# A change to a kernel

A Trainium2 kernel in Tile for eight cores. Each change is traced through the code before it is run; then its result is given, and at the end why.

## The inputs

From the reference program:

~~~python
kernel_name = 'mk_seq_preln_d1_jaxref_r2_4bee9c'
~~~

The reference program's inputs, by name, type and shape, before any split over the cores:

~~~text
L0_attn_x: bfloat16 [8, 1024, 512]
L0_attn_in_proj_w: bfloat16 [2048, 512]
L0_attn_conv_w: bfloat16 [1024, 1, 4]
L0_attn_conv_b: bfloat16 [1024]
L0_attn_x_proj_w: bfloat16 [33, 1024]
L0_attn_dt_w: bfloat16 [1024, 1]
L0_attn_dt_b: bfloat16 [1024]
L0_attn_A_log: bfloat16 [16]
L0_attn_D_param: bfloat16 [1024]
L0_attn_out_proj_w: bfloat16 [512, 1024]
L0_ffn_rhs: bfloat16 [512, 512]
~~~

## The kernel

This version passes the check below. Lines that stand in the diff are not repeated here, as marked.

~~~python
from contextlib import ExitStack
from concourse import bass, mybir
from concourse.kernels.custom_comms.mesh import tile_mesh_allgather_device
from concourse.masks import make_identity
# ... lines 5 to 10 stand in the diff
L = 1024
D = 512
DI = 1024
# ... lines 14 to 20 stand in the diff
    nc = tc.nc
    out = outs[0]
    es = ExitStack()
    const = es.enter_context(tc.tile_pool(name="const", bufs=1))
    big = es.enter_context(tc.tile_pool(name="big", bufs=1))
    psum = es.enter_context(tc.tile_pool(name="psum", bufs=4, space=bass.MemoryType.PSUM))
# ... lines 27 to 84 stand in the diff
        if flip[0]:
# ... lines 86 to 284 stand in the diff
            qT = po.tile([128, D], BF16, name="qT")
            nc.scalar.copy(out=qT[:], in_=pt[:, 0:D])
            pa2 = ps()
# ... lines 288 to 298 stand in the diff
~~~

## The check

Each version is built for the chip and then run in the instruction-level simulator with its race detector on. The run must end, and the outputs must be finite and agree with the reference within bounds. A version can fail by a data race, a semaphore race, a deadlock, NaN or inf, wrong values, a read of memory that it has not written, or a refusal by the build. The simulator fills memory that was never written with NaN and refuses most reads of bytes that still belong to an earlier tile. Tile gives a tile its slot at its first write; tiles of one tag take their slots in the order in which the code first writes them, while other ready work may be reordered; a deadlock over slots is found when the kernel is built.

## Change 1, to the kernel above

~~~diff
--- before.py
+++ after.py
@@ -5,6 +5,7 @@
 F32 = mybir.dt.float32
 BF16 = mybir.dt.bfloat16
 FP16 = mybir.dt.float16
+I32 = mybir.dt.int32
 ACT = mybir.ActivationFunctionType
 OP = mybir.AluOpType
 AX = mybir.AxisListType
@@ -14,7 +15,10 @@
 S = 16
 NCH = 8
 CLN = 23.02585092994046
+DEAD = 87.5
 MAGIC = 12582912.0
+RW = 2 * DI + 66
+TS = (16, 32, 64, 128)
 def input_shard_spec():
     return {"L0_attn_x": (("core_a", "core_b", "hbm"), None, None)}
 def kernel(tc, ins, outs):
@@ -27,58 +31,65 @@
     def ps(dtype=F32):
         n = 1024 if dtype == F32 else 2048
         return psum.tile([128, n], dtype, tag="ps", name="ps")
+    x_sb = big.tile([128, NCH, D], BF16, name="x_sb")
+    xv = ins["L0_attn_x"].rearrange("o (c p) d -> p (o c) d", p=128)
+    xcT = big.tile([128, 8, L], BF16, name="xcT")
+    szT = big.tile([128, 8, L], BF16, name="szT")
+    du = big.tile([128, NCH, RW], BF16, name="du")
+    woT = big.tile([128, 8, D], BF16, name="woT")
+    rq = big.tile([128, 4, D], BF16, name="rq")
+    rsb = big.tile([128, D], F32, name="rsb")
+    yT = big.tile([128, 8, L], BF16, name="yT")
+    wraw = du[:].rearrange("p c w -> p (c w)")[:, 0:16 * D].rearrange("p (b d) -> p b d", d=D)
+    xn = szT[:, 0:4, :].rearrange("p a (b d) -> p (a b) d", d=D)
+    win_v = ins["L0_attn_in_proj_w"].rearrange("(b p) c -> p b c", p=128)
+    for q4 in range(4):
+        nc.sync.dma_start(out=x_sb[:, 2 * q4:2 * q4 + 2], in_=xv[:, 2 * q4:2 * q4 + 2])
+    for q4 in range(4):
+        nc.scalar.dma_start(out=wraw[:, 4 * q4:4 * q4 + 4], in_=win_v[:, 4 * q4:4 * q4 + 4])
     ident = const.tile([128, 128], BF16, name="ident")
     make_identity(nc, ident[:])
-    tri_inc = const.tile([128, 128], BF16, name="tri_inc")
-    tri_str = const.tile([128, 128], FP16, name="tri_str")
-    tri_inc16 = const.tile([128, 128], FP16, name="tri_inc16")
-    nc.gpsimd.memset(tri_inc[:], 1.0)
-    nc.gpsimd.affine_select(out=tri_inc[:], in_=tri_inc[:], pattern=[[1, 128]], compare_op=OP.is_ge,
-                            fill=0.0, base=0, channel_multiplier=-1)
-    nc.vector.tensor_copy(out=tri_inc16[:], in_=tri_inc[:])
-    nc.gpsimd.memset(tri_str[:], 1.0)
-    nc.gpsimd.affine_select(out=tri_str[:], in_=tri_str[:], pattern=[[1, 128]], compare_op=OP.is_ge,
-                            fill=0.0, base=-1, channel_multiplier=-1)
+    cb = const.tile([128, 2, 8], BF16, name="cb")
+    convw = const.tile([128, 8, 4], BF16, name="convw")
+    nc.gpsimd.dma_start(out=convw[:], in_=ins["L0_attn_conv_w"].rearrange("(b p) o k -> p b (o k)", p=128))
+    nc.gpsimd.dma_start(out=cb[:, 0, :], in_=ins["L0_attn_conv_b"].rearrange("(b p) -> p b", p=128))
+    nc.gpsimd.dma_start(out=cb[:, 1, :], in_=ins["L0_attn_D_param"].rearrange("(b p) -> p b", p=128))
+    xpraw = const.tile([33, DI], BF16, name="xpraw")
+    nc.sync.dma_start(out=xpraw[:], in_=ins["L0_attn_x_proj_w"][:, :])
+    a_raw = const.tile([128, S], BF16, name="a_raw")
+    nc.sync.dma_start(out=a_raw[:], in_=ins["L0_attn_A_log"][None, :].broadcast_to([128, S]))
+    dtw = const.tile([128, DI], BF16, name="dtw")
+    nc.sync.dma_start(out=dtw[:], in_=ins["L0_attn_dt_w"].rearrange("d o -> o d").broadcast_to([128, DI]))
+    dtb = const.tile([128, DI], BF16, name="dtb")
+    nc.sync.dma_start(out=dtb[:], in_=ins["L0_attn_dt_b"][None, :].broadcast_to([128, DI]))
+    convw_f = const.tile([128, 8, 4], F32, name="convw_f")
+    nc.vector.tensor_copy(out=convw_f[:], in_=convw[:])
+    cbf = const.tile([128, 2, 8], F32, name="cbf")
+    nc.vector.tensor_copy(out=cbf[:], in_=cb[:])
+    cln = const.tile([128, 1], F32, name="cln")
+    nc.vector.memset(cln[:], CLN)
+    tri_inc = const.tile([128, 4, 128], BF16, name="tri_inc")
+    tri_str = const.tile([128, 4, 128], FP16, name="tri_str")
+    tri_i16 = const.tile([128, 128], FP16, name="tri_i16")
+    for tile_, base in ((tri_inc, 0), (tri_str, -1)):
+        nc.gpsimd.memset(tile_[:], 1.0)
+        nc.gpsimd.affine_select(out=tile_[:], in_=tile_[:], pattern=[[0, 4], [1, 128]], compare_op=OP.is_ge,
+                                fill=0.0, base=base, channel_multiplier=-1)
+        for i, T in enumerate(TS[:3]):
+            nc.gpsimd.affine_select(out=tile_[:, i, :], in_=tile_[:, i, :], pattern=[[-T, 128 // T], [0, T]],
+                                    compare_op=OP.is_ge, fill=0.0, base=0, channel_multiplier=1)
+    nc.vector.tensor_copy(out=tri_i16[:], in_=tri_inc[:, 3, :])
     sel127 = const.tile([128, 128], BF16, name="sel127")
     nc.gpsimd.memset(sel127[:], 1.0)
     nc.gpsimd.affine_select(out=sel127[:], in_=sel127[:], pattern=[[0, 128]], compare_op=OP.is_ge,
                             fill=0.0, base=-127, channel_multiplier=1)
-    a_raw = const.tile([128, S], BF16, name="a_raw")
-    nc.sync.dma_start(out=a_raw[:], in_=ins["L0_attn_A_log"][None, :].broadcast_to([128, S]))
-    a_sc = const.tile([128, S], F32, name="a_sc")
-    nc.scalar.activation(a_sc[:], a_raw[:], ACT.Exp)
-    dtw = const.tile([128, DI], BF16, name="dtw")
-    nc.sync.dma_start(out=dtw[:], in_=ins["L0_attn_dt_w"].rearrange("d o -> o d").broadcast_to([128, DI]))
-    dtb = const.tile([128, DI], BF16, name="dtb")
-    nc.sync.dma_start(out=dtb[:], in_=ins["L0_attn_dt_b"][None, :].broadcast_to([128, DI]))
-    convw = const.tile([128, 8, 4], BF16, name="convw")
-    nc.sync.dma_start(out=convw[:], in_=ins["L0_attn_conv_w"].rearrange("(b p) o k -> p b (o k)", p=128))
-    convw_f = const.tile([128, 8, 4], F32, name="convw_f")
-    nc.vector.tensor_copy(out=convw_f[:], in_=convw[:])
-    cb = const.tile([128, 2, 8], BF16, name="cb")
-    nc.sync.dma_start(out=cb[:, 0, :], in_=ins["L0_attn_conv_b"].rearrange("(b p) -> p b", p=128))
-    nc.sync.dma_start(out=cb[:, 1, :], in_=ins["L0_attn_D_param"].rearrange("(b p) -> p b", p=128))
-    cbf = const.tile([128, 2, 8], F32, name="cbf")
-    nc.vector.tensor_copy(out=cbf[:], in_=cb[:])
-    xcT = big.tile([128, 8, L], BF16, name="xcT")
-    szT = big.tile([128, 8, L], BF16, name="szT")
-    x_sb = big.tile([128, NCH, D], BF16, name="x_sb")
-    nc.sync.dma_start(out=x_sb[:], in_=ins["L0_attn_x"].rearrange("o (c p) d -> p (o c) d", p=128))
-    woT = big.tile([128, 8, D], BF16, name="woT")
-    rq = big.tile([128, 4, D], BF16, name="rq")
-    rsb = big.tile([128, D], F32, name="rsb")
-    xp = big.tile([128, NCH, 33], F32, name="xp")
-    delta = big.tile([128, NCH, DI], BF16, name="delta")
-    u = big.tile([128, NCH, DI], BF16, name="u")
-    def transpose_blocks(dst_fn, src_fn, n, k_of):
-        i = 0
-        while i < n:
-            cnt = min(16, n - i)
-            p = ps(BF16)
-            for j in range(cnt):
-                nc.tensor.transpose(p[:, j * 128:(j + 1) * 128], src_fn(i + j), ident[:])
-            dst_fn(i, cnt, p)
-            i += cnt
+    ind = const.tile([128, NCH, 32], FP16, name="ind")
+    nc.gpsimd.memset(ind[:], 0.0)
+    for tl, T in enumerate(TS):
+        for c in range(NCH):
+            nc.vector.memset(ind[0:T, c, tl * 8 + c:tl * 8 + c + 1], 1.0)
+    id32 = const.tile([32, 32], F32, name="id32")
+    nc.vector.tensor_copy(out=id32[:], in_=ident[0:32, 0:32])
     flip = [0]
     def evac(dst, src):
         flip[0] ^= 1
@@ -86,199 +97,309 @@
             nc.vector.tensor_copy(out=dst, in_=src)
         else:
             nc.scalar.copy(out=dst, in_=src)
-    def layernorm_stats(pool, src, n, name):
-        st = pool.tile([128, n, 6], F32, name=name + "st", tag=name + "st")
-        mv = pool.tile([128, n, 2], F32, name=name + "mv", tag=name + "mv")
-        for c in range(n):
-            nc.vector.bn_stats(out=st[:, c, :], in_=src(c))
+    wk = es.enter_context(tc.tile_pool(name="wk", bufs=2))
+    pes = ExitStack()
+    pa = pes.enter_context(tc.tile_pool(name="pa", bufs=1))
+    xnT = pa.tile([128, 4, L], BF16, name="xnT")
+    winT = pa.tile([128, 4, 2 * DI], BF16, name="winT")
+    xpT = pa.tile([128, 8, 33], BF16, name="xpT")
+    diag = pa.tile([128, 8, 4, 128], BF16, name="diag")
+    xi = pa.tile([128, 8, L + 3], BF16, name="xi")
+    st = pa.tile([128, NCH, 6], F32, name="st")
+    mv = pa.tile([128, NCH, 2], F32, name="mv")
+    rs = pa.tile([128, NCH], F32, name="rs")
+    nc.vector.memset(xi[:, :, 0:3], 0.0)
+    def win_transposes(b):
+        p = ps(BF16)
+        for k in range(4):
+            for j in range(4):
+                nc.tensor.transpose(p[:, (k * 4 + j) * 128:(k * 4 + j + 1) * 128], wraw[:, b + j, k * 128:(k + 1) * 128], ident[:])
+        evac(winT[:, :, b * 128:(b + 4) * 128], p[:].rearrange("p (k t) -> p k t", k=4))
+    for g in range(2):
+        cs = slice(4 * g, 4 * g + 4)
+        for c in range(4 * g, 4 * g + 4):
+            nc.vector.bn_stats(out=st[:, c, :], in_=x_sb[:, c, :])
             nc.vector.bn_aggr(out=mv[:, c, :], in_=st[:, c, :])
-        rs = pool.tile([128, n], F32, name=name + "rs", tag=name + "rs")
-        nc.vector.tensor_scalar(out=rs[:], in0=mv[:, :, 1], scalar1=1e-5, scalar2=None, op0=OP.add)
-        nc.scalar.activation(rs[:], rs[:], ACT.Sqrt)
-        nc.vector.reciprocal(out=rs[:], in_=rs[:])
-        return mv, rs
-    with tc.tile_pool(name="pa", bufs=1) as pa:
-        mv, rs = layernorm_stats(pa, lambda c: x_sb[:, c, :], NCH, "ln1")
-        xn = pa.tile([128, NCH, D], BF16, name="xn")
-        for c in range(NCH):
+        nc.vector.tensor_scalar(out=rs[:, cs], in0=mv[:, cs, 1], scalar1=1e-5, scalar2=None, op0=OP.add)
+        nc.scalar.activation(rs[:, cs], rs[:, cs], ACT.Sqrt)
+        nc.vector.reciprocal(out=rs[:, cs], in_=rs[:, cs])
+        for c in range(4 * g, 4 * g + 4):
             nc.vector.tensor_scalar(out=xn[:, c, :], in0=x_sb[:, c, :], scalar1=mv[:, c, 0:1], scalar2=rs[:, c:c + 1],
                                     op0=OP.subtract, op1=OP.mult)
-        xnT = pa.tile([128, 4, L], BF16, name="xnT")
-        for cp in range(0, NCH, 4):
-            p = ps(BF16)
-            for c in range(4):
-                for k in range(4):
-                    nc.tensor.transpose(p[:, (k * 4 + c) * 128:(k * 4 + c + 1) * 128], xn[:, cp + c, k * 128:(k + 1) * 128], ident[:])
-            evac(xnT[:, :, cp * 128:(cp + 4) * 128], p[:].rearrange("p (k t) -> p k t", k=4))
-        winT = pa.tile([128, 4, 2 * DI], BF16, name="winT")
-        wraw = pa.tile([128, 16, D], BF16, name="wraw")
-        nc.sync.dma_start(out=wraw[:, 0:8], in_=ins["L0_attn_in_proj_w"][0:DI, :].rearrange("(b p) c -> p b c", p=128))
-        nc.scalar.dma_start(out=wraw[:, 8:16], in_=ins["L0_attn_in_proj_w"][DI:2 * DI, :].rearrange("(b p) c -> p b c", p=128))
-        for b in range(0, 16, 4):
-            p = ps(BF16)
-            for k in range(4):
-                for j in range(4):
-                    nc.tensor.transpose(p[:, (k * 4 + j) * 128:(k * 4 + j + 1) * 128], wraw[:, b + j, k * 128:(k + 1) * 128], ident[:])
-            evac(winT[:, :, b * 128:(b + 4) * 128], p[:].rearrange("p (k t) -> p k t", k=4))
-        xpraw = pa.tile([33, DI], BF16, name="xpraw")
-        nc.sync.dma_start(out=xpraw[:], in_=ins["L0_attn_x_proj_w"][:, :])
-        xpT = pa.tile([128, 8, 33], BF16, name="xpT")
         p = ps(BF16)
-        for k in range(8):
-            nc.tensor.transpose(p[:, k * 34:k * 34 + 33], xpraw[:, k * 128:(k + 1) * 128], ident[0:33, 0:33])
-        nc.vector.tensor_copy(out=xpT[:], in_=p[:, 0:8 * 34].rearrange("p (k t) -> p k t", t=34)[:, :, 0:33])
-        woraw = pa.tile([128, 4, DI], BF16, name="woraw")
-        nc.scalar.dma_start(out=woraw[:], in_=ins["L0_attn_out_proj_w"].rearrange("(b p) d -> p b d", p=128))
-        for k0 in range(0, 8, 4):
-            p = ps(BF16)
-            for k in range(4):
-                for b in range(4):
-                    nc.tensor.transpose(p[:, (k * 4 + b) * 128:(k * 4 + b + 1) * 128], woraw[:, b, (k0 + k) * 128:(k0 + k + 1) * 128], ident[:])
-            evac(woT[:, k0:k0 + 4, :], p[:].rearrange("p (k t) -> p k t", k=4))
-        rraw = pa.tile([128, 4, D], BF16, name="rraw")
-        nc.scalar.dma_start(out=rraw[:], in_=ins["L0_ffn_rhs"].rearrange("(b p) d -> p b d", p=128))
-        rT = pa.tile([128, 4, D], BF16, name="rT")
-        p = ps(BF16)
-        for n in range(4):
-            for b in range(4):
-                nc.tensor.transpose(p[:, (n * 4 + b) * 128:(n * 4 + b + 1) * 128], rraw[:, b, n * 128:(n + 1) * 128], ident[:])
-        evac(rT[:], p[:].rearrange("p (k t) -> p k t", k=4))
-        rsc = pa.tile([128, 4], F32, name="rsc")
-        nc.vector.tensor_reduce(out=rsc[:], in_=rT[:], axis=AX.X, op=OP.max, apply_absolute_value=True)
-        nc.vector.tensor_scalar(out=rsc[:], in0=rsc[:], scalar1=1e-12, scalar2=1.0 / 127.0, op0=OP.max, op1=OP.mult)
-        rin = pa.tile([128, 4], F32, name="rin")
-        nc.vector.reciprocal(out=rin[:], in_=rsc[:])
-        rqf = pa.tile([128, 4, D], F32, name="rqf")
-        rqT = pa.tile([128, 4, D], BF16, name="rqT")
-        for n in range(4):
-            nc.vector.tensor_scalar(out=rqf[:, n, :], in0=rT[:, n, :], scalar1=rin[:, n:n + 1], scalar2=MAGIC, op0=OP.mult, op1=OP.add)
-            nc.vector.tensor_scalar(out=rqT[:, n, :], in0=rqf[:, n, :], scalar1=-MAGIC, scalar2=None, op0=OP.add)
-        p = ps(BF16)
-        for k in range(4):
-            for n in range(4):
-                nc.tensor.transpose(p[:, (k * 4 + n) * 128:(k * 4 + n + 1) * 128], rqT[:, n, k * 128:(k + 1) * 128], ident[:])
-        evac(rq[:], p[:].rearrange("p (k t) -> p k t", k=4))
-        scr = nc.dram_tensor("rscale_scr", [4, 128], F32)
-        nc.sync.dma_start(out=scr[:, :].rearrange("n p -> p n"), in_=rsc[:])
-        nc.sync.dma_start(out=rsb[:], in_=scr[:, :].rearrange("n p -> (n p)")[None, :].broadcast_to([128, D]))
-        diag = pa.tile([128, 32, 128], BF16, name="diag")
-        for i in range(32):
-            nc.gpsimd.tensor_scalar(out=diag[:, i, :], in0=ident[:], scalar1=convw_f[:, i // 4, i % 4:i % 4 + 1], scalar2=0.0,
-                                    op0=OP.mult, op1=OP.add)
-        xi = pa.tile([128, 8, L + 3], BF16, name="xi")
-        nc.vector.memset(xi[:, :, 0:3], 0.0)
-        for b in range(8):
-            p = ps()
-            for h in range(2):
-                for k in range(4):
-                    nc.tensor.matmul(p[:, h * 512:(h + 1) * 512], winT[:, k, b * 128:(b + 1) * 128], xnT[:, k, h * 512:(h + 1) * 512],
-                                     start=(k == 0), stop=(k == 3))
+        for c in range(4):
+            for k in range(4):
+                nc.tensor.transpose(p[:, (k * 4 + c) * 128:(k * 4 + c + 1) * 128], xn[:, 4 * g + c, k * 128:(k + 1) * 128], ident[:])
+        evac(xnT[:, :, g * 512:(g + 1) * 512], p[:].rearrange("p (k t) -> p k t", k=4))
+        win_transposes(4 * g)
+    p = ps(BF16)
+    for k in range(8):
+        nc.tensor.transpose(p[:, k * 34:k * 34 + 33], xpraw[:, k * 128:(k + 1) * 128], ident[0:33, 0:33])
+    nc.vector.tensor_copy(out=xpT[:], in_=p[:, 0:8 * 34].rearrange("p (k t) -> p k t", t=34)[:, :, 0:33])
+    DVE_CONV = (1, 3, 6)
+    for b in range(8):
+        if b not in DVE_CONV:
+            for t in range(4):
+                nc.gpsimd.tensor_scalar(out=diag[:, b, t, :], in0=ident[:], scalar1=convw_f[:, b, t:t + 1], scalar2=0.0,
+                                        op0=OP.mult, op1=OP.add)
+    dD = const.tile([128, 8, 128], BF16, name="dD")
+    for b in range(8):
+        nc.gpsimd.tensor_scalar(out=dD[:, b, :], in0=ident[:], scalar1=cbf[:, 1, b:b + 1], scalar2=0.0, op0=OP.mult, op1=OP.add)
+    def xi_mm(b):
+        p = ps()
+        for h in range(2):
+            for k in range(4):
+                nc.tensor.matmul(p[:, h * 512:(h + 1) * 512], winT[:, k, b * 128:(b + 1) * 128], xnT[:, k, h * 512:(h + 1) * 512],
+                                 start=(k == 0), stop=(k == 3))
+        if b in DVE_CONV:
+            nc.scalar.copy(out=xi[:, b, 3:], in_=p[:])
+        else:
             evac(xi[:, b, 3:], p[:])
+    def conv(b):
+        if b in DVE_CONV:
+            acc = wk.tile([128, DI], F32, name="zd", tag="zd", bufs=1)
+            nc.vector.tensor_scalar(out=acc[:], in0=xi[:, b, 0:L], scalar1=convw_f[:, b, 0:1], scalar2=None, op0=OP.mult)
+            for t in range(1, 4):
+                nc.vector.scalar_tensor_tensor(out=acc[:], in0=xi[:, b, t:t + L], scalar=convw_f[:, b, t:t + 1], in1=acc[:],
+                                               op0=OP.mult, op1=OP.add)
+            src = acc[:]
+        else:
             p2 = ps()
             for h in range(2):
                 for t in range(4):
-                    nc.tensor.matmul(p2[:, h * 512:(h + 1) * 512], diag[:, b * 4 + t, :], xi[:, b, h * 512 + t:h * 512 + t + 512],
+                    nc.tensor.matmul(p2[:, h * 512:(h + 1) * 512], diag[:, b, t, :], xi[:, b, h * 512 + t:h * 512 + t + 512],
                                      start=(t == 0), stop=(t == 3))
-            nc.scalar.activation(xcT[:, b, :], p2[:], ACT.Silu, bias=cbf[:, 0, b:b + 1])
-        for b in range(8):
-            p = ps()
-            for h in range(2):
-                for k in range(4):
-                    nc.tensor.matmul(p[:, h * 512:(h + 1) * 512], winT[:, k, DI + b * 128:DI + (b + 1) * 128], xnT[:, k, h * 512:(h + 1) * 512],
-                                     start=(k == 0), stop=(k == 3))
-            nc.scalar.activation(szT[:, b, :], p[:], ACT.Silu)
+            src = p2[:]
+        nc.scalar.activation(xcT[:, b, :], src, ACT.Silu, bias=cbf[:, 0, b:b + 1])
+    for b in range(8):
+        xi_mm(b)
+        if b:
+            conv(b - 1)
+        if b == 3:
+            win_transposes(8)
+        if b == 6:
+            win_transposes(12)
+    conv(7)
+    a_sc = const.tile([128, S], F32, name="a_sc")
+    amin = const.tile([128, 1], F32, name="amin")
+    bc = [du[:, c, 2 * DI:RW].bitcast(F32) for c in range(NCH)]
+    for c in range(NCH):
         p = ps()
-        for c in range(NCH):
-            for k in range(8):
-                nc.tensor.matmul(p[:, c * 64:c * 64 + 33], xcT[:, k, c * 128:(c + 1) * 128], xpT[:, k, :], start=(k == 0), stop=(k == 7))
-        nc.vector.tensor_copy(out=xp[:], in_=p[:, 0:512].rearrange("p (c t) -> p c t", t=64)[:, :, 0:33])
-        for c in range(NCH):
-            zd = pa.tile([128, DI], F32, name="zd", bufs=2)
-            nc.vector.scalar_tensor_tensor(out=zd[:], in0=dtw[:], scalar=xp[:, c, 0:1], in1=dtb[:], op0=OP.mult, op1=OP.add)
-            nc.scalar.activation(delta[:, c, :], zd[:], ACT.Softplus)
-            p = ps(BF16)
-            for k in range(8):
-                nc.tensor.transpose(p[:, k * 128:(k + 1) * 128], xcT[:, k, c * 128:(c + 1) * 128], ident[:])
-            nc.vector.tensor_tensor(out=u[:, c, :], in0=p[:, 0:1024], in1=delta[:, c, :], op=OP.mult)
-    ypool = es.enter_context(tc.tile_pool(name="ypool", bufs=1))
-    yT = ypool.tile([128, 8, L], F32, name="yT")
-    for b in range(8):
-        nc.gpsimd.tensor_scalar(out=yT[:, b, :], in0=xcT[:, b, :], scalar1=cbf[:, 1, b:b + 1], scalar2=0.0, op0=OP.mult, op1=OP.add)
-    wes = ExitStack()
-    wk = wes.enter_context(tc.tile_pool(name="wk", bufs=2))
-    def state_pass(s):
+        for k in range(8):
+            nc.tensor.matmul(p[:, 0:33], xcT[:, k, c * 128:(c + 1) * 128], xpT[:, k, :], start=(k == 0), stop=(k == 7))
+        nc.vector.tensor_copy(out=bc[c], in_=p[:, 0:33])
+        zd = wk.tile([128, DI], F32, name="zd", tag="zd", bufs=1)
+        nc.vector.scalar_tensor_tensor(out=zd[:], in0=dtw[:], scalar=bc[c][:, 0:1], in1=dtb[:], op0=OP.mult, op1=OP.add)
+        nc.scalar.activation(du[:, c, 0:DI], zd[:], ACT.Softplus)
+    nc.scalar.activation(a_sc[:], a_raw[:], ACT.Exp)
+    nc.vector.tensor_reduce(out=amin[:], in_=a_sc[:, 1:S], axis=AX.X, op=OP.min)
+    for c in range(NCH):
+        p = ps(BF16)
+        for k in range(8):
+            nc.tensor.transpose(p[:, k * 128:(k + 1) * 128], xcT[:, k, c * 128:(c + 1) * 128], ident[:])
+        nc.vector.tensor_tensor(out=du[:, c, DI:2 * DI], in0=p[:, 0:1024], in1=du[:, c, 0:DI], op=OP.mult)
+    fl = ps()
+    for c in range(NCH):
+        mm = wk.tile([128, DI], FP16, name="m", tag="m")
+        nc.vector.tensor_scalar(out=mm[:], in0=du[:, c, 0:DI], scalar1=amin[:, 0:1], scalar2=CLN, op0=OP.mult, op1=OP.min)
+        for h in range(2):
+            nc.tensor.matmul(fl[0:32, h * 512:(h + 1) * 512], ind[:, c, :], mm[:, h * 512:(h + 1) * 512], start=(c == 0), stop=(c == 7))
+    fmin = const.tile([32, 1], F32, name="fmin")
+    nc.vector.tensor_reduce(out=fmin[:], in_=fl[0:32, :], axis=AX.X, op=OP.min)
+    ft = ps()
+    nc.tensor.matmul(ft[0:1, 0:32], fmin[:], id32[:], start=True, stop=True)
+    fv = const.tile([1, 8], F32, name="fv")
+    nc.vector.tensor_reduce(out=fv[:, 0:1], in_=ft[0:1, 0:8], axis=AX.X, op=OP.min)
+    nc.vector.tensor_reduce(out=fv[:, 1:3], in_=ft[0:1, 8:16].rearrange("p (a b) -> p a b", b=4), axis=AX.X, op=OP.min)
+    nc.vector.tensor_reduce(out=fv[:, 3:7], in_=ft[0:1, 16:24].rearrange("p (a b) -> p a b", b=2), axis=AX.X, op=OP.min)
+    nc.vector.tensor_reduce(out=fv[:, 7:8], in_=ft[0:1, 24:32], axis=AX.X, op=OP.min)
+    fi = const.tile([1, 8], I32, name="fi")
+    nc.vector.tensor_scalar(out=fi[:], in0=fv[:], scalar1=DEAD, scalar2=None, op0=OP.is_ge)
+    def decay(dl, uu, s, tr, use_act):
+        m = wk.tile([128, DI], FP16, name="m", tag="m")
+        nc.vector.tensor_scalar(out=m[:], in0=dl, scalar1=a_sc[:, s:s + 1], scalar2=CLN, op0=OP.mult, op1=OP.min)
+        q = ps()
+        for h in range(2):
+            nc.tensor.matmul(q[:, h * 512:(h + 1) * 512], tri_str[:, tr, :], m[:, h * 512:(h + 1) * 512], start=True, stop=True)
+        P = wk.tile([128, DI], BF16, name="P", tag="P")
+        nc.scalar.activation(P[:], q[:], ACT.Exp, scale=-1.0)
+        R = wk.tile([128, DI], BF16, name="R", tag="R")
+        qc = wk.tile([128, DI], FP16, name="qc", tag="qc")
+        if use_act:
+            nc.scalar.activation(qc[:], q[:], ACT.Relu, scale=-1.0, bias=cln[:, 0:1])
+            nc.scalar.activation(R[:], qc[:], ACT.Exp, scale=-1.0, bias=cln[:, 0:1])
+        else:
+            nc.vector.tensor_scalar(out=qc[:], in0=q[:], scalar1=CLN, scalar2=None, op0=OP.min)
+            nc.scalar.activation(R[:], qc[:], ACT.Exp)
+        V = wk.tile([128, DI], BF16, name="V", tag="V")
+        nc.gpsimd.tensor_tensor(out=V[:], in0=R[:], in1=uu, op=OP.mult)
+        return m, P, V
+    def mix(P, V, b_col, tr):
+        tb = wk.tile([128, 128], BF16, name="tb", tag="tb")
+        nc.gpsimd.tensor_scalar(out=tb[:], in0=tri_inc[:, tr, :], scalar1=b_col, scalar2=0.0, op0=OP.mult, op1=OP.add)
+        w = ps()
+        for h in range(2):
+            nc.tensor.matmul(w[:, h * 512:(h + 1) * 512], tb[:], V[:, h * 512:(h + 1) * 512], start=True, stop=True)
+        X = wk.tile([128, DI], BF16, name="X", tag="X")
+        nc.vector.tensor_tensor(out=X[:], in0=w[:], in1=P[:], op=OP.mult)
+        return X
+    def cdiag(c_col):
+        dc = wk.tile([128, 128], BF16, name="dc", tag="dc")
+        nc.scalar.activation(dc[:], ident[:], ACT.Copy, scale=c_col)
+        return dc
+    def state_pass(s, first):
         hprev = None
         for c in range(NCH):
-            m = wk.tile([128, DI], FP16, name="m")
-            nc.vector.tensor_scalar(out=m[:], in0=delta[:, c, :], scalar1=a_sc[:, s:s + 1], scalar2=CLN, op0=OP.mult, op1=OP.min)
-            tb = wk.tile([128, 128], BF16, name="tb")
-            nc.gpsimd.tensor_scalar(out=tb[:], in0=tri_inc[:], scalar1=xp[:, c, 1 + s:2 + s], scalar2=0.0, op0=OP.mult, op1=OP.add)
-            dc = wk.tile([128, 128], BF16, name="dc")
-            nc.gpsimd.tensor_scalar(out=dc[:], in0=ident[:], scalar1=xp[:, c, 17 + s:18 + s], scalar2=0.0, op0=OP.mult, op1=OP.add)
-            q = ps()
-            for h in range(2):
-                nc.tensor.matmul(q[:, h * 512:(h + 1) * 512], tri_str[:], m[:, h * 512:(h + 1) * 512], start=True, stop=True)
-            P = wk.tile([128, DI], BF16, name="P")
-            nc.scalar.activation(P[:], q[:], ACT.Exp, scale=-1.0)
-            R = wk.tile([128, DI], BF16, name="R")
-            qc = wk.tile([128, DI], FP16, name="qc")
-            nc.vector.tensor_scalar(out=qc[:], in0=q[:], scalar1=CLN, scalar2=None, op0=OP.min)
-            nc.scalar.activation(R[:], qc[:], ACT.Exp)
-            V = wk.tile([128, DI], BF16, name="V")
-            nc.vector.tensor_tensor(out=V[:], in0=R[:], in1=u[:, c, :], op=OP.mult)
-            w = ps()
-            for h in range(2):
-                nc.tensor.matmul(w[:, h * 512:(h + 1) * 512], tb[:], V[:, h * 512:(h + 1) * 512], start=True, stop=True)
-            X = wk.tile([128, DI], BF16, name="X")
-            nc.vector.tensor_tensor(out=X[:], in0=w[:], in1=P[:], op=OP.mult)
-            if hprev is not None:
+            m, P, V = decay(du[:, c, 0:DI], du[:, c, DI:2 * DI], s, 3, False)
+            X = mix(P, V, bc[c][:, 1 + s:2 + s], 3)
+            dc = cdiag(bc[c][:, 17 + s:18 + s])
+            if c:
                 qi = ps()
                 for h in range(2):
-                    nc.tensor.matmul(qi[:, h * 512:(h + 1) * 512], tri_inc16[:], m[:, h * 512:(h + 1) * 512], start=True, stop=True)
-                Ai = wk.tile([128, DI], BF16, name="Ai")
+                    nc.tensor.matmul(qi[:, h * 512:(h + 1) * 512], tri_i16[:], m[:, h * 512:(h + 1) * 512], start=True, stop=True)
+                Ai = wk.tile([128, DI], BF16, name="Ai", tag="Ai")
                 nc.scalar.activation(Ai[:], qi[:], ACT.Exp, scale=-1.0)
                 hb = ps()
                 for h in range(2):
                     nc.tensor.matmul(hb[:, h * 512:(h + 1) * 512], sel127[:], hprev[:, h * 512:(h + 1) * 512], start=True, stop=True)
-                F = wk.tile([128, DI], BF16, name="F")
-                nc.vector.tensor_tensor(out=F[:], in0=hb[:], in1=Ai[:], op=OP.mult)
-                H = wk.tile([128, DI], BF16, name="H")
-                nc.vector.tensor_tensor(out=H[:], in0=X[:], in1=F[:], op=OP.add)
+                nc.vector.tensor_tensor(out=Ai[:], in0=hb[:], in1=Ai[:], op=OP.mult)
+                H = wk.tile([128, DI], BF16, name="H", tag="H")
+                nc.vector.tensor_tensor(out=H[:], in0=X[:], in1=Ai[:], op=OP.add)
             else:
                 H = X
             hprev = H
             y = ps()
             for b in range(8):
-                nc.tensor.matmul(y[:, b * 128:(b + 1) * 128], H[:, b * 128:(b + 1) * 128], dc[:], start=True, stop=True)
-            nc.vector.tensor_tensor(out=yT[:, :, c * 128:(c + 1) * 128], in0=y[:].rearrange("p (b t) -> p b t", b=8),
-                                    in1=yT[:, :, c * 128:(c + 1) * 128], op=OP.add)
-    for s in range(S):
-        state_pass(s)
-    wes.close()
-    with tc.tile_pool(name="post", bufs=2) as po:
-        gT = po.tile([128, 8, L], BF16, name="gT", bufs=1)
-        for b in range(8):
-            nc.vector.tensor_tensor(out=gT[:, b, :], in0=yT[:, b, :], in1=szT[:, b, :], op=OP.mult)
-        res = po.tile([128, NCH, D], BF16, name="res", bufs=1)
-        for c in range(NCH):
+                nc.tensor.matmul(y[:, b * 128:(b + 1) * 128], H[:, b * 128:(b + 1) * 128], dc[:], start=True, stop=not first)
+                if first:
+                    nc.tensor.matmul(y[:, b * 128:(b + 1) * 128], dD[:, b, :], xcT[:, b, c * 128:(c + 1) * 128], start=False, stop=True)
+            yv = yT[:, :, c * 128:(c + 1) * 128]
+            if first:
+                nc.scalar.copy(out=yv, in_=y[:].rearrange("p (b t) -> p b t", b=8))
+            else:
+                nc.vector.tensor_tensor(out=yv, in0=y[:].rearrange("p (b t) -> p b t", b=8), in1=yv, op=OP.add)
+    state_pass(0, True)
+    for b in range(8):
+        p = ps()
+        for h in range(2):
+            for k in range(4):
+                nc.tensor.matmul(p[:, h * 512:(h + 1) * 512], winT[:, k, DI + b * 128:DI + (b + 1) * 128], xnT[:, k, h * 512:(h + 1) * 512],
+                                 start=(k == 0), stop=(k == 3))
+        th = wk.tile([128, L], BF16, name="th", tag="th")
+        nc.scalar.activation(th[:], p[:], ACT.Tanh, scale=0.5)
+        nc.vector.scalar_tensor_tensor(out=szT[:, b, :], in0=th[:], scalar=1.0, in1=p[:], op0=OP.add, op1=OP.mult)
+    pes.close()
+    with tc.tile_pool(name="lb", bufs=1, reuse_waits="tile") as lb:
+        woraw = lb.tile([128, 4, DI], BF16, name="woraw")
+        nc.sync.dma_start(out=woraw[:], in_=ins["L0_attn_out_proj_w"].rearrange("(b p) d -> p b d", p=128))
+        rraw = lb.tile([128, 4, D], BF16, name="rraw")
+        nc.sync.dma_start(out=rraw[:], in_=ins["L0_ffn_rhs"].rearrange("(b p) d -> p b d", p=128))
+        for k0 in range(0, 8, 4):
+            p = ps(BF16)
+            for k in range(4):
+                for b in range(4):
+                    nc.tensor.transpose(p[:, (k * 4 + b) * 128:(k * 4 + b + 1) * 128], woraw[:, b, (k0 + k) * 128:(k0 + k + 1) * 128], ident[:])
+            nc.scalar.mul(out=woT[:, k0:k0 + 4, :], in_=p[:].rearrange("p (k t) -> p k t", k=4), mul=0.5)
+        rT = lb.tile([128, 4, D], BF16, name="rT")
+        p = ps(BF16)
+        for n in range(4):
+            for b in range(4):
+                nc.tensor.transpose(p[:, (n * 4 + b) * 128:(n * 4 + b + 1) * 128], rraw[:, b, n * 128:(n + 1) * 128], ident[:])
+        nc.scalar.copy(out=rT[:], in_=p[:].rearrange("p (k t) -> p k t", k=4))
+        rsc = lb.tile([128, 4], F32, name="rsc")
+        nc.vector.tensor_reduce(out=rsc[:], in_=rT[:], axis=AX.X, op=OP.max, apply_absolute_value=True)
+        nc.vector.tensor_scalar(out=rsc[:], in0=rsc[:], scalar1=1e-12, scalar2=1.0 / 127.0, op0=OP.max, op1=OP.mult)
+        rin = lb.tile([128, 4], F32, name="rin")
+        nc.vector.reciprocal(out=rin[:], in_=rsc[:])
+        rqf = lb.tile([128, 4, D], F32, name="rqf")
+        for n in range(4):
+            nc.gpsimd.tensor_scalar(out=rqf[:, n, :], in0=rT[:, n, :], scalar1=rin[:, n:n + 1], scalar2=MAGIC, op0=OP.mult, op1=OP.add)
+        rqT = lb.tile([128, 4, D], BF16, name="rqT")
+        nc.gpsimd.tensor_scalar(out=rqT[:], in0=rqf[:], scalar1=-MAGIC, scalar2=1.0, op0=OP.add, op1=OP.mult)
+        p = ps(BF16)
+        for k in range(4):
+            for n in range(4):
+                nc.tensor.transpose(p[:, (k * 4 + n) * 128:(k * 4 + n + 1) * 128], rqT[:, n, k * 128:(k + 1) * 128], ident[:])
+        nc.scalar.copy(out=rq[:], in_=p[:].rearrange("p (k t) -> p k t", k=4))
+        scr = nc.dram_tensor("rscale_scr", [4, 128], F32)
+        nc.sync.dma_start(out=scr[:, :].rearrange("n p -> p n"), in_=rsc[:])
+        nc.sync.dma_start(out=rsb[:], in_=scr[:, :].rearrange("n p -> (n p)")[None, :].broadcast_to([128, D]))
+    res_ = ExitStack()
+    rows = res_.enter_context(tc.tile_pool(name="rows", bufs=1))
+    def gather(T, c0):
+        n = 128 // T
+        t = rows.tile([128, RW], BF16, name=f"row{T}_{c0}", tag=f"row{T}_{c0 if T < 64 else (c0 // 2) % 2}")
+        for i in range(n):
+            nc.sync.dma_start(out=t[i * T:(i + 1) * T, :], in_=du[0:T, c0 + i, :])
+        return t
+    def unit(T, c0, row=None):
+        tr = TS.index(T)
+        n = 128 // T
+        r = du[:, c0, :] if T == 128 else row[:]
+        dl, uu, b_c = r[:, 0:DI], r[:, DI:2 * DI], r[:, 2 * DI:RW].bitcast(F32)
+        y = ps()
+        for s in range(1, S):
+            _, P, V = decay(dl, uu, s, tr, s % 4 == 0)
+            X = mix(P, V, b_c[:, 1 + s:2 + s], tr)
+            dc = cdiag(b_c[:, 17 + s:18 + s])
+            for b in range(8):
+                nc.tensor.matmul(y[:, b * 128:(b + 1) * 128], X[:, b * 128:(b + 1) * 128], dc[:], start=(s == 1 and b % 4 == 0), stop=(s == S - 1),
+                                 skip_group_check=True)
+        for i in range(n):
+            yv = yT[:, :, (c0 + i) * 128:(c0 + i) * 128 + T]
+            nc.vector.tensor_tensor(out=yv, in0=y[:].rearrange("p (b t) -> p b t", b=8)[:, :, i * T:(i + 1) * T], in1=yv, op=OP.add)
+    row16 = gather(16, 0)
+    row32 = [gather(32, 0), gather(32, 4)]
+    vals = [nc.values_load(fi[0:1, i:i + 1], min_val=0, max_val=1, skip_runtime_bounds_check_because="comparison result") for i in range(8)]
+    def half(h):
+        with tc.If(vals[1 + h] == 1) as cb_:
+            unit(32, 4 * h, row32[h])
+        with cb_.Else():
+            for p_ in range(2):
+                c0 = 4 * h + 2 * p_
+                with tc.If(vals[3 + 2 * h + p_] == 1) as cc_:
+                    unit(64, c0, gather(64, c0))
+                with cc_.Else():
+                    unit(128, c0)
+                    unit(128, c0 + 1)
+    with tc.If(vals[7] == 1) as cf:
+        with tc.If(vals[0] == 1) as ca:
+            unit(16, 0, row16)
+        with ca.Else():
+            half(0)
+            half(1)
+    with cf.Else():
+        for s in range(1, S):
+            state_pass(s, False)
+    res_.close()
+    po = es.enter_context(tc.tile_pool(name="post", bufs=2))
+    for hh in range(2):
+        for c in range(4 * hh, 4 * hh + 4):
+            cs = slice(c * 128, (c + 1) * 128)
+            nc.vector.tensor_tensor(out=szT[:, :, cs], in0=yT[:, :, cs], in1=szT[:, :, cs], op=OP.mult)
             p = ps()
             for k in range(8):
-                nc.tensor.matmul(p[:, 0:D], gT[:, k, c * 128:(c + 1) * 128], woT[:, k, :], start=(k == 0), stop=(k == 7))
+                nc.tensor.matmul(p[:, 0:D], szT[:, k, cs], woT[:, k, :], start=(k == 0), stop=False)
+            nc.tensor.matmul(p[:, 0:D], ident[:], x_sb[:, c, :], start=False, stop=True)
             x1 = po.tile([128, D], F32, name="x1")
-            nc.vector.tensor_tensor(out=x1[:], in0=p[:, 0:D], in1=x_sb[:, c, :], op=OP.add)
-            mv2, rs2 = layernorm_stats(po, lambda _: x1[:], 1, "ln2")
-            xn2 = po.tile([128, D], F32, name="xn2")
-            nc.vector.tensor_scalar(out=xn2[:], in0=x1[:], scalar1=mv2[:, 0, 0:1], scalar2=rs2[:, 0:1], op0=OP.subtract, op1=OP.mult)
-            am = po.tile([128, 1], F32, name="am")
-            nc.vector.tensor_reduce(out=am[:], in_=xn2[:], axis=AX.X, op=OP.max, apply_absolute_value=True)
-            ls = po.tile([128, 1], F32, name="ls")
-            nc.vector.tensor_scalar(out=ls[:], in0=am[:], scalar1=1e-12, scalar2=1.0 / 127.0, op0=OP.max, op1=OP.mult)
-            li = po.tile([128, 1], F32, name="li")
-            nc.vector.reciprocal(out=li[:], in_=ls[:])
+            sm = po.tile([128, 8], F32, name="sm")
+            nc.scalar.activation(x1[:], p[:, 0:D], ACT.Copy, accum_out=sm[:, 0:1])
+            nc.vector.tensor_scalar(out=sm[:, 1:2], in0=sm[:, 0:1], scalar1=-1.0 / D, scalar2=None, op0=OP.mult)
+            xm = po.tile([128, D], F32, name="xm")
+            nc.vector.tensor_scalar(out=xm[:], in0=x1[:], scalar1=sm[:, 1:2], scalar2=None, op0=OP.add)
+            sq = po.tile([128, D], F32, name="sq")
+            nc.scalar.activation(sq[:], xm[:], ACT.Square, accum_out=sm[:, 2:3])
+            nc.vector.tensor_reduce(out=sm[:, 4:5], in_=xm[:], axis=AX.X, op=OP.max, apply_absolute_value=True)
+            nc.vector.tensor_scalar(out=sm[:, 3:4], in0=sm[:, 2:3], scalar1=1.0 / D, scalar2=1e-5, op0=OP.mult, op1=OP.add)
+            nc.scalar.activation(sm[:, 3:4], sm[:, 3:4], ACT.Sqrt)
+            nc.vector.reciprocal(out=sm[:, 3:4], in_=sm[:, 3:4])
+            nc.vector.tensor_scalar(out=sm[:, 5:6], in0=sm[:, 4:5], scalar1=sm[:, 3:4], scalar2=1e-12, op0=OP.mult, op1=OP.max)
+            nc.vector.tensor_scalar(out=sm[:, 5:6], in0=sm[:, 5:6], scalar1=1.0 / 127.0, scalar2=None, op0=OP.mult)
+            nc.vector.reciprocal(out=sm[:, 6:7], in_=sm[:, 5:6])
             qf = po.tile([128, D], F32, name="qf")
-            nc.vector.tensor_scalar(out=qf[:], in0=xn2[:], scalar1=li[:, 0:1], scalar2=MAGIC, op0=OP.mult, op1=OP.add)
+            nc.vector.tensor_scalar(out=qf[:], in0=xm[:], scalar1=sm[:, 3:4], scalar2=sm[:, 6:7], op0=OP.mult, op1=OP.mult)
             qb = po.tile([128, D], BF16, name="qb")
-            nc.vector.tensor_scalar(out=qb[:], in0=qf[:], scalar1=-MAGIC, scalar2=None, op0=OP.add)
+            nc.vector.tensor_scalar(out=qb[:], in0=qf[:], scalar1=MAGIC, scalar2=-MAGIC, op0=OP.add, op1=OP.add)
             pt = ps(BF16)
             for k in range(4):
                 nc.tensor.transpose(pt[:, k * 128:(k + 1) * 128], qb[:, k * 128:(k + 1) * 128], ident[:])
@@ -288,11 +409,10 @@
             for k in range(4):
                 nc.tensor.matmul(pa2[:, 0:D], qT[:, k * 128:(k + 1) * 128], rq[:, k, :], start=(k == 0), stop=(k == 3))
             t1 = po.tile([128, D], F32, name="t1")
-            nc.vector.scalar_tensor_tensor(out=t1[:], in0=pa2[:, 0:D], scalar=ls[:, 0:1], in1=rsb[:], op0=OP.mult, op1=OP.mult)
-            nc.vector.tensor_tensor(out=res[:, c, :], in0=t1[:], in1=x1[:], op=OP.add)
-        every = po.tile([128, 8, D], BF16, name="every", bufs=2)
-        for c in range(NCH):
+            nc.vector.scalar_tensor_tensor(out=t1[:], in0=pa2[:, 0:D], scalar=sm[:, 5:6], in1=rsb[:], op0=OP.mult, op1=OP.mult)
+            res = po.tile([128, D], BF16, name="res", bufs=4)
+            nc.gpsimd.tensor_tensor(out=res[:], in0=t1[:], in1=x1[:], op=OP.add)
             every = po.tile([128, 8, D], BF16, name="every", bufs=2)
-            tile_mesh_allgather_device(tc, every[:], res[:, c, :], "R p f -> S p R f", replica_groups=[list(range(8))])
+            tile_mesh_allgather_device(tc, every[:], res[:], "R p f -> S p R f", replica_groups=[list(range(8))])
             nc.sync.dma_start(out=out[:, c * 128:(c + 1) * 128, :].rearrange("r p d -> p r d"), in_=every[:])
     es.close()
~~~

### Trace

1. Hunks in order.
   - Constants: `I32`, `DEAD`, `RW = 2114`, `TS` are added.
   - Setup: the `big` tiles become x_sb, xcT, szT, du, woT, rq, rsb and a BF16 yT. `wraw` is a view of `du`, `xn` a view of `szT`. Loads move between the sync, scalar and gpsimd queues. Four block-triangular masks, `ind` and `id32` are added.
   - Front: pool `pa` opens beside `wk`; three convolution blocks move to VectorE.
   - Flags: `fl`, `ft`, `fv`, `fi` are computed.
   - Scan: `state_pass(0, True)` always runs. States 1 to 15 run under `tc.If` through `unit` or `state_pass`.
   - Gate by Tanh; pool `lb` with `reuse_waits="tile"`; pool `rows`; a rewritten tail with `res` at bufs=4 and a single `every`.

2. Space. const, padded to 32 B: 256+32+64+2048+32+2048+2048+128+64+32+1024+1024+256+256+512+128+2048+64+32+32+32+32 = 12192. big: 8192+16384+16384+33824+8192+4096+2048+16384 = 105504. wk: ten tags of 4096 (zd once, nine at 2 x 2048), plus tb and dc at 512 each, = 41984. pa: 8192+16384+544+8192+16448+192+64+32 = 50048. The sum is 209728 against about 208 KiB, so about 3,100 B are free. `lb` (about 28.8 KB), `rows` (five tags of about 4256 B) and `post` (about 45.1 KB, giving 204800) come in turn after `pa` closes. It fits, narrowly.

3. Are the aliases safe? `wraw` covers the first 8192 of 16912 elements of `du`. Its last readers are `win_transposes(12)` at b=6; the first `du` write is `nc.vector.tensor_copy(out=bc[c]...` after `conv(7)`. Both go through tile `du`, so Tile sees the write-after-read. `xn` merges a and b of `szT[:, 0:4, :]` contiguously to [128, 8, 512]; `szT` is next written in the gate loop, after the transposes. `bc[c]` starts at byte 4228c+4096, a multiple of 4, and 66 bf16 make 33 F32. All are legal.

4. Is every operand written before use? `diag` lacks blocks 1, 3, 6, but `conv` takes the VectorE arm there. `xi[:, :, 0:3]` is zeroed and `xi[:, b, 3:]` is filled to 1027; tap t=3 reads 3:1027. `du` is filled for every c: bc, then Softplus into 0:DI, then the product into DI:2*DI. `fl[0:32]` is fully written because `ind` has 32 columns. Nothing unwritten is met.

5. Masks. The first `affine_select` keeps col − p + base ≥ 0. For block i, `pattern=[[-T, 128 // T], [0, T]]` with multiplier 1 keeps p ≥ T·blk. For T=16, column 20 keeps p from 16 to 20 in `tri_inc` and 16 to 19 in `tri_str`, which is a cumulative sum inside the block. The view has one free dimension against a two-entry pattern of the same 128 elements; whether the builder accepts that is unseen, and the Trainium skill does not say.

6. Flags. Column `tl * 8 + c` of `ind` has ones on rows 0:T, so row 8·tl+c of `fl` sums the first T rows of chunk c. Start is at c=0 for each half, and the halves lie in two banks. `fmin` is [32,1]; the matmul against `id32` gives [1,32]. `fv` slots are 0 for T=16, 1:3 for T=32 halves, 3:7 for T=64 pairs, 7 for T=128. `vals[1 + h]` and `vals[3 + 2 * h + p_]` agree; h=1, p_=1 takes slot 6, chunks 6 and 7, which is c0=6.

7. Does skipping rows beyond T change values? Suppose the first T rows sum to at least 87.5 for the smallest a of states 1 to 15. At t=T the strict sum is then ≥ 87.5, P is about 1e-38, and R is at most e^23, so the product is near e^-64. The dropped y is negligible. At t=127 the strict sum omits row 127, whose term is at most 23, so the carry is at most about e^-41. State 0 is outside `amin` but has its full pass. If any chunk fails T=128, `cf.Else` runs the complete recurrence. No value fault follows.

8. PSUM accumulation in `unit`: `start=(s == 1 and b % 4 == 0)`. At s=1, b=0 clears bank 0 of the pair and b=4 clears bank 1; b=1 to 3 and 5 to 7 find clear bits and overwrite. At s=2 all eight add, and s=15 stops. The PSUM page says a matmul without `first_mm` overwrites where the bit is clear, and that matmuls land in issue order. The eight share inputs X and dc, become ready together, and keep code order. In `state_pass(0, True)` each b opens, adds the `dD` product at once, then b+1 clears the bits; block b needs no more additions, and its data stays.

9. Slots. PSUM tag `ps` has four two-bank slots. First writes in `unit` run q1, w1, y, q2, w2, ..., q15, w15. With y held, three slots are left for q and w. `state_pass` runs q, w, qi, hb, y with nothing held across chunks. In `wk`, `hprev` holds X of c=0 while X of c=1 takes the second slot. `zd` with one slot alternates writer and Silu or Softplus reader. No cycle appears.

10. Branches. Row tiles for T=16 and 32 are loaded outside the branches, and `gather(64, c0)` inside its own. c0=0 and 4 share tag `row64_0`; Tile schedules each If as a unit, and the second write waits for the first's readers. Row copies such as `t[0:16] <- du[0:16, 0, :]`, last `t[112:128] <- du[0:16, 7, :]`, cover all 128 partitions. Cores may branch differently, which changes time only; no exchange sits inside an If.

11. Pools over old bytes. `lb` lies where xnT and winT lay, last read by the gate matmuls. `reuse_waits="tile"` is a builder option whose body is unseen; its name promises waits per overlapped tile. `rows` and `post` take the default.

12. Engine rules. GpSimd touches SBUF only (V, tb, diag, dD, rqf, rqT, res among others). The gate's VectorE instruction has one PSUM input, p, beside SBUF `th`. `szT` is (tanh(x/2)+1)·x = 2·silu, offset by `mul=0.5` on woT. `cdiag` uses a [128,1] scale, which the ScalarE page allows. Relu(CLN−q) then exp(CLN−·) equals exp(min(q, CLN)). The gpsimd loads are plain bf16 copies of about 1024 short runs each.

13. Tail. x1 comes from the matmul with the identity product added; the sum, centred square and rstd are standard. `qb` adds and subtracts MAGIC in one instruction; VectorE computes in FP32, so it rounds between, and a miss would only shift by a quantisation step. BF16 yT takes at most a few adds on the short path and 15 on the long one; that loosens values slightly. `res` slots of four are reused only after their sends. The dropped outer `every` was never written, so it held no slot.

14. Weighing. No certain fault was found. Remaining risks are the pattern form in step 5, `reuse_waits`, the margin of about 3,100 B, and bf16 accumulation. The riskiest new access is the `wraw` view of `du`, closed by both users naming the same tile. The forecast is a pass.

Verdict before the run: it passes the check (chance of passing: 76 in 100).

### Result

The version produced NaN or inf.

~~~text
concourse.bass_interp.WorkerFailure: Worker process crashed during simulation: 1 (exit code 1), 2 (exit code 1), 3 (exit code 1), 4 (exit code 1), 5 (exit code 1), 6 (exit code 1), 7 (exit code 1), 8 (exit code 1)
Worker 1 raised bass_rust.NonfiniteError: du_106 has 1 nan elements, 0.002956480605487228%
(The other workers' errors are in this exception's `raised`, and on stderr.)
~~~

## Trying a fix

Worker 1's message reports one NaN read from `du_106`, 0.002956480605487228% of the elements: one in 33824, which is 16 x 2114. That is the slice `du[0:16, c0 + i, :]` which `gather(16, 0)` copies. The last 66 bf16 columns of each row were written as 33 F32 numbers through `bc[c]`. The DMA reads them as BF16, so the low half of an F32 mantissa can have all eight bf16 exponent bits set: a NaN pattern made from sound data. The line `nc.sync.dma_start(out=t[...], in_=du[0:T, c0 + i, :])`, added by the change, sets it off. A repair can move the same bytes under a type valid for the whole row. The one line in `gather` serves T = 16, 32 and 64. `unit(128, c0)` reads each part under its own type.

~~~diff
--- before.py
+++ after.py
@@ -331,5 +331,5 @@
         t = rows.tile([128, RW], BF16, name=f"row{T}_{c0}", tag=f"row{T}_{c0 if T < 64 else (c0 // 2) % 2}")
         for i in range(n):
-            nc.sync.dma_start(out=t[i * T:(i + 1) * T, :], in_=du[0:T, c0 + i, :])
+            nc.sync.dma_start(out=t[i * T:(i + 1) * T, :].bitcast(F32), in_=du[0:T, c0 + i, :].bitcast(F32))
         return t
     def unit(T, c0, row=None):
~~~

A row of 2114 bf16 elements is 4228 bytes, thus 1057 F32 words, and each chunk starts at 4228c, a multiple of 4. The tail then reads as its true F32 values. A word of two bf16 values takes its exponent from the upper one, so it is finite when that value is. No space is added. Later faults in the branches or the tail may have been hidden, which leaves some risk. Chance of passing: 82 in 100.

The patched version passed the check.

The run confirms that the F32 view of both sides is accepted, and the check then finds no non-finite value. It only quiets the check: the same bytes move as before, and no part of the change or overlap is given up. The output does not show whether the arm with `gather(64, c0)` was taken. The patched version was not run on a chip. No other printed line needs the same mending.

## Why change 1 failed

The simulator tests an operand at the dtype of its access. That follows from the element count in the message and from the patch, which changes only that dtype. The eight copies of `gather(16, 0)` stand before every `tc.If`. Each sees 16 x 33 = 528 low halves. If their bits are about uniform, roughly 1 in 256 reads as a NaN or an infinity.

Before the change these numbers lay in `xp`, an F32 tile of its own, and no DMA read it. No stored value was wrong after the change either, since `unit` reads the columns through `r[:, 2 * DI:RW].bitcast(F32)`.

On a chip this is a plain same-dtype copy, which the DMA page describes as a memcpy, so the bytes arrive intact and only the checker objects.

The trace in hindsight. Step 10 went wrong. It followed `nc.sync.dma_start(out=t[i * T:(i + 1) * T, :], in_=du[0:T, c0 + i, :])` for partition coverage, "last `t[112:128] <- du[0:16, 7, :]`", and did not ask under which dtype the copy reads its bytes.

Step 3 had already recorded that "66 bf16 make 33 F32", but tested only byte alignment. Joining the two steps shows a BF16 read over F32 bits, in a simulator whose check fails on NaN. The compute reads were safe: every other printed reader of the F32 values in those columns uses the F32 view, and `dl` and `uu` stop at `2 * DI`.

Step 4's "Nothing unwritten is met" stands, but it does not answer whether written bytes are finite under the reader's dtype. Step 14 named the `wraw` view as riskiest, although `wraw` and its load share BF16. The byte sums of step 2 recount correctly. Step 11 is too narrow: `lb` takes 28736 bytes and `xnT` and `winT` together only 24576, so `lb` reaches past them over other tiles of `pa`, whose last readers the step does not name. The failure did not come from there. The pattern form that step 5 left open was accepted, since the patched version keeps it and passes.

To carry over. When a change packs F32 values into a BF16 tile by `bitcast`, check the dtype of every later access that spans those columns, plain DMA copies included. The simulator may read the low halves of F32 values as NaN.
